# A change to a kernel

A Trainium2 kernel in Tile for eight cores. Each change is traced through the code before it is run; then its result is given, and at the end why.

## The inputs

From the reference program:

~~~python
kernel_name = 'mk_early_fusion_d1_tok_img768_r4_2a2ab4'
~~~

The reference program's inputs, by name, type and shape, before any split over the cores:

~~~text
x: bfloat16 [32, 3, 96, 96]
txt: bfloat16 [32, 128, 192]
L0_tok_ln1_g: bfloat16 [768]
L0_tok_ln1_b: bfloat16 [768]
L0_tok_W_lin: bfloat16 [768, 192]
L0_tok_b_lin: bfloat16 [192]
L0_tok_ln2_g: bfloat16 [192]
L0_tok_ln2_b: bfloat16 [192]
L0_tok_pos_embedding: bfloat16 [1, 37, 192]
L0_tok_cls_token: bfloat16 [1, 1, 192]
L0_attn_Wq: bfloat16 [192, 192]
L0_attn_bq: bfloat16 [192]
L0_attn_Wk: bfloat16 [192, 192]
L0_attn_bk: bfloat16 [192]
L0_attn_Wv: bfloat16 [192, 192]
L0_attn_bv: bfloat16 [192]
L0_ffn_ln1_g: bfloat16 [192]
L0_ffn_ln1_b: bfloat16 [192]
L0_ffn_in_w: bfloat16 [576, 192]
L0_ffn_in_b: bfloat16 [576]
L0_ffn_out_w: bfloat16 [192, 192]
L0_ffn_out_b: bfloat16 [192]
L0_ffn_mlp_w1: bfloat16 [192, 768]
L0_ffn_mlp_b1: bfloat16 [768]
L0_ffn_mlp_w2: bfloat16 [768, 192]
L0_ffn_mlp_b2: bfloat16 [192]
L0_ffn_ln2_g: bfloat16 [192]
L0_ffn_ln2_b: bfloat16 [192]
L0_ffn_gate_w: bfloat16 [4, 192]
L0_ffn_gate_b: bfloat16 [4]
L0_ffn_exp_w1: bfloat16 [4, 192, 768]
L0_ffn_exp_b1: bfloat16 [4, 768]
L0_ffn_exp_w2: bfloat16 [4, 768, 192]
L0_ffn_exp_b2: bfloat16 [4, 192]
~~~

## The kernel

This version passes the check below. Parts that the changes do not touch are left out, as marked.

~~~python
import concourse.bass as bass
import concourse.tile as tile
from concourse import mybir
from concourse.masks import make_identity
from concourse.libnrt import ArmIdentity
from concourse.kernels.custom_comms.operand import get_peer_info
BF = mybir.dt.bfloat16
F32 = mybir.dt.float32
ALU = mybir.AluOpType
ACTF = mybir.ActivationFunctionType
AX = mybir.AxisListType
ET = mybir.EngineType
E = 192
HC = 96
HID = 768
NH = 12
NF = 332
BT = 166
TC = (0, 204)
IC = (128, 167)
BS = (0, 167)
TQ = (0, 37)
IQ = (128, 0)
FC = (0, 204, 128)
EPS = 1e-5
def input_shard_spec():
    ax = ("core_a", "core_b", "hbm")
    return {"x": (ax, None, None, None), "txt": (ax, None, None)}
def dap(t, off, dims):
    a = t[tuple(slice(None) for _ in t.shape)]
    return bass.AP(a.tensor, off, [list(d) for d in dims])
def kernel(tc, ins, outs):
    nc = tc.nc
    out = outs[0]
    I = ins
    V, S, P, T = nc.vector, nc.scalar, nc.gpsimd, nc.tensor
    def cp(eng, o, i):
        if eng is S:
            S.copy(o, i)
        else:
            eng.tensor_copy(o, i)
# ... lines 42 to 46 left out
    ):
# ... lines 48 to 50 left out
        def ps1(g, dt=F32):
            n = 512 if dt == F32 else 1024
            return (PA, PB)[g].tile([128, n], dt, name=f"b{g}", tag=f"b{g}")
        manual = tc.manual_schedule(engines={ET.PE, ET.Activation, ET.DVE, ET.Pool, ET.SP})
        manual.__enter__()
        X = W.tile([112, 4, 64, 16], BF, name="X")
        WL = W.tile([112, 8, E], BF, name="WL")
        lg = W.tile([112, 2, 46], BF, name="lg")
        ht = W.tile([128, 6, E], BF, name="ht")
        warm = W.tile([128, 512], BF, name="warm")
        V.memset(warm[:].bitcast(F32), 0.0)
        actw = W.tile([1, 8], F32, name="actw")
# ... lines 63 to 69 left out
        def keep_warm(n):
            for _ in range(n):
                T.matmul(wps[:], warm[:, 0:128], warm[:], start=True, stop=True)
        keep_warm(20)
        def fill(g, n):
            p_ = ps1(g)
            for _ in range(n):
                T.matmul(p_[:], warm[:, 0:128], warm[:], start=True, stop=True)
        def ldx(eng, c, b):
            dst = X[c * 16:c * 16 + 16, b, 1:37, :].rearrange("p n q -> p (n q)").rearrange("p (f x) -> p f x", f=6)
            eng.dma_start(dst, dap(I["x"], b * 27648 + c * 9216, [[96, 16], [16 * 96, 6], [1, 96]]))
        def ldw(eng, c, hf):
            p0 = hf * 64 + c * 16
            eng.dma_start(WL[p0:p0 + 16, :, :],
                          dap(I["L0_tok_W_lin"], (hf * 24 + c) * E, [[48 * E, 16], [3 * E, 8], [1, E]]))
        SP = nc.sync
        rw = W.tile([1, 4, E], BF, name="rw")
        for k, nm in enumerate(("L0_tok_ln1_g", "L0_tok_ln1_b")):
            P.dma_start(lg[0:48, k, :], dap(I[nm], 0, [[1, 3], [48, 16], [1, 46]]))
        for c in range(3):
            ldw(P, c, 1)
# ... lines 91 to 94 left out
        for b in (2, 3):
            for c in range(3):
                ldx((S, SP)[(3 * b + c) % 2], c, b)
        SP.dma_start(rw[:, 0, :], dap(I["L0_tok_b_lin"], 0, [[E, 1], [1, E]]))
        P.dma_start(ht[:, 0:4, :], I["txt"].rearrange("b t d -> t b d"))
        neghalf = W.tile([128, 8], F32, name="neghalf")
        P.memset(neghalf[:], -0.5)
        ident = W.tile([128, 128], BF, name="ident")
        make_identity(nc, ident[:])
        pos = W.tile([37, E], BF, name="pos")
        SP.dma_start(rw[:, 1, :], dap(I["L0_tok_ln2_g"], 0, [[E, 1], [1, E]]))
        SP.dma_start(rw[:, 2, :], dap(I["L0_tok_ln2_b"], 0, [[E, 1], [1, E]]))
        SP.dma_start(rw[:, 3, :], dap(I["L0_tok_cls_token"], 0, [[E, 1], [1, E]]))
        SP.dma_start(pos[:], dap(I["L0_tok_pos_embedding"], 0, [[E, 37], [1, E]]))
        wA = W.tile([96, 3, 2, 256], BF, name="wA")
        V.memset(wA[:, 1, :, E:256], 0.0)
        for k, n in enumerate("qkv"):
            P.dma_start(wA[:, k, :, 0:E], I[f"L0_attn_W{n}"].rearrange("(c p) d -> p c d", p=96))
        for k, n in enumerate("qk"):
            SP.dma_start(wA[:, k, :, E:E + 1], dap(I[f"L0_attn_b{n}"], 0, [[1, 96], [96, 2], [1, 1]]))
        WvT = W.tile([128, 2, E], BF, name="WvT")
        V.memset(WvT[64:128, 1, :], 0.0)
        SP.dma_start(WvT[64:65, 1, :], dap(I["L0_attn_bv"], 0, [[E, 1], [1, E]]))
        ones = W.tile([128, 128], BF, name="ones")
        V.memset(ones[:], 1.0)
        lnr = W.tile([4, E], BF, name="lnr")
        Win = W.tile([96, 6, E], BF, name="Win")
        Won = W.tile([96, 2, E], BF, name="Won")
        WqkT = W.tile([128, 2, 2, 384], BF, name="WqkT")
        WvT2 = W.tile([128, 2, 12, 17], BF, name="WvT2")
        owT = W.tile([128, 2, E], BF, name="owT")
        gwn = W.tile([4, E], BF, name="gwn")
        gwT = W.tile([128, 2, 4], BF, name="gwT")
        bv = WqkT[64:65, 1, :, :].rearrange("p k (h d) -> p (k h) d", d=32)
        W1 = W.tile([128, 5, 2, HID], BF, name="W1")
        W2 = W.tile([128, 5, 6, E], BF, name="W2")
        MB2 = W.tile([128, E], BF, name="MB2")
        EB2 = W.tile([4, E], BF, name="EB2")
        def late_memsets():
            P.memset(WqkT[:, 1, :, :].bitcast(F32), 0.0)
            P.memset(WqkT[:, 0, :, :].bitcast(F32), 0.0)
            P.memset(bv[:, 12:24, 16:17], 1.0)
            P.memset(WvT2[:], 0.0)
            P.memset(WvT2[64:65, 1, :, 16:17], 1.0)
            P.memset(owT[64:128, 1, :], 0.0)
            P.memset(gwT[64:128, 1, :], 0.0)
            for e in range(5):
                P.memset(W1[64:128, e, 1, :].bitcast(F32), 0.0)
        def late_loads():
            SP.dma_start(Win[:], I["L0_ffn_in_w"].rearrange("(c p) e -> p c e", p=96))
            for k, nm in enumerate(("ln1_g", "ln1_b", "ln2_g", "ln2_b")):
                SP.dma_start(lnr[k:k + 1, :], dap(I["L0_ffn_" + nm], 0, [[E, 1], [1, E]]))
            SP.dma_start(bv[:, :, 0:16], dap(I["L0_ffn_in_b"], 0, [[2 * E, 1], [16, 24], [1, 16]]))
            SP.dma_start(WvT2[64:65, 1, :, 0:16], dap(I["L0_ffn_in_b"], 2 * E, [[E, 1], [16, 12], [1, 16]]))
            SP.dma_start(Won[:], dap(I["L0_ffn_out_w"], 0, [[E, 96], [96 * E, 2], [1, E]]))
            SP.dma_start(owT[64:65, 1, :], dap(I["L0_ffn_out_b"], 0, [[E, 1], [1, E]]))
            SP.dma_start(gwn[:], I["L0_ffn_gate_w"][:, :])
            SP.dma_start(gwT[64:65, 1, :], dap(I["L0_ffn_gate_b"], 0, [[4, 1], [1, 4]]))
            SP.dma_start(W1[:, 0, 0, :], I["L0_ffn_mlp_w1"][0:128, :])
            SP.dma_start(W1[0:64, 0, 1, :], I["L0_ffn_mlp_w1"][128:192, :])
            SP.dma_start(W1[64:65, 0, 1, :], dap(I["L0_ffn_mlp_b1"], 0, [[HID, 1], [1, HID]]))
            SP.dma_start(W2[:, 0, :, :], I["L0_ffn_mlp_w2"].rearrange("(p k) d -> p k d", k=6))
            SP.dma_start(MB2[:], dap(I["L0_ffn_mlp_b2"], 0, [[0, 128], [1, E]]))
            SP.dma_start(EB2[:], I["L0_ffn_exp_b2"][:, :])
            SP.dma_start(W1[64:65, 1:5, 1, :], dap(I["L0_ffn_exp_b1"], 0, [[4 * HID, 1], [HID, 4], [1, HID]]))
            for e in (1, 3):
                SP.dma_start(W1[:, e:e + 2, 0, :], dap(I["L0_ffn_exp_w1"], (e - 1) * E * HID,
                                                       [[HID, 128], [E * HID, 2], [1, HID]]))
                SP.dma_start(W1[0:64, e:e + 2, 1, :], dap(I["L0_ffn_exp_w1"], (e - 1) * E * HID + 128 * HID,
                                                          [[HID, 64], [E * HID, 2], [1, HID]]))
                SP.dma_start(W2[:, e:e + 2, :, :], dap(I["L0_ffn_exp_w2"], (e - 1) * HID * E,
                                                       [[6 * E, 128], [HID * E, 2], [1, 6 * E]]))
        def rstd(ve, n, rows=128):
            r = K.tile([128, 8], F32, name="rstd", tag="rstd", bufs=8)
            P.tensor_tensor(r[0:rows, 0:n], ve, neghalf[0:rows, 0:n], ALU.pow)
            return r
        def stats(srcs, n):
            mv = K.tile([128, 4, 2], F32, name="mv", tag="mv", bufs=8)
            for i, (src, rows) in enumerate(srcs):
                st = K.tile([128, 6], F32, name="st", tag="st", bufs=4)
                V.bn_stats(st[0:rows], src)
                V.bn_aggr(mv[0:rows, i, :], st[0:rows])
            return mv
        xn = W.tile([128, 6, 256], BF, name="xn")
        xnT = [W.tile([128, 2, 384], BF, name=f"xnT{g}") for g in range(2)]
        def xn_stats(i0, n):
            mv = stats([(ht[:, i, :], 128) for i in range(i0, i0 + n)], n)
            ve = K.tile([128, 8], F32, name="ve", tag="ve", bufs=8)
            V.tensor_scalar(ve[:, 0:n], mv[:, 0:n, 1], EPS, None, ALU.add)
            return mv, rstd(ve[:, 0:n], n)
        def xn_norm(i0, n, mv, r):
            for k in range(n):
                V.tensor_scalar(xn[:, i0 + k, 0:E], ht[:, i0 + k, :], mv[:, k, 0:1], r[:, k:k + 1],
                                ALU.subtract, ALU.mult)
        lgf = W.tile([112, 2, 22], F32, name="lgf")
        V.tensor_copy(lgf[0:64], lg[0:64, :, 0:22])
        V.tensor_copy(lgf[64:112], lg[0:48, :, 24:46])
        LB = W.tile([112, 8], BF, name="LB")
# ... lines 193 to 197 left out
        XQ = W.tile([112, 4, 64, 8], BF, name="XQ")
        V.memset(XQ[:, :, 37:64, :], 0.0)
        V.memset(XQ[:, :, 0:1, :], 0.0)
        def shift(g):
            V.tensor_copy(X[64:112, 2 * g:2 * g + 2, 1:37, 0:8], X[0:48, 2 * g:2 * g + 2, 1:37, 8:16])
            S.activation(XQ[:, 2 * g:2 * g + 2, 1:37, :], X[:, 2 * g:2 * g + 2, 1:37, 0:8], ACTF.Square)
        WG = W.tile([112, 8, 200], BF, name="WG")
# ... lines 205 to 211 left out
        perm = W.tile([128, 128], BF, name="perm")
        V.memset(perm[:], 0.0)
        possel = W.tile([37, 128], BF, name="possel")
        V.memset(possel[:], 0.0)
        selrow = W.tile([1, 128], BF, name="selrow")
        V.memset(selrow[:], 0.0)
        selrest = W.tile([1, 128], BF, name="selrest")
# ... lines 219 to 234 left out
        BC = W.tile([128, 2, E], F32, name="BC")
        BIASB, CS = BC[:, 0, :], BC[:, 1, :]
        POSB = W.tile([128, E], BF, name="POSB")
        G2M = W.tile([128, E], BF, name="G2M")
        tk = W.tile([128, 2, E], F32, name="tk")
        sm = W.tile([128, 2, 4], F32, name="sm")
        def patches(g):
            pp = ps1(g)
            xg = X[:, 2 * g:2 * g + 2, :, :].rearrange("p b n q -> p (b n) q")
            xqg = XQ[:, 2 * g:2 * g + 2, :, :].rearrange("p b n q -> p (b n) q")
            for q in range(8):
                T.matmul(pp[:, 0:193], xg[:, :, q], WG[:, q, 0:193], start=q == 0, stop=q == 7)
            for q in range(8):
                T.matmul(pp[:, 193:194], xqg[:, :, q], ones[0:112, 0:1], start=q == 0, stop=q == 7)
            return pp
        def patch_ln(g, pp):
# ... lines 251 to 261 left out
            ve = K.tile([128, 8], F32, name="ve", tag="ve", bufs=8)
# ... lines 263 to 271 left out
        def text_ln():
            mv = K.tile([128, 4, 2], F32, name="mv", tag="mv", bufs=8)
            ve = K.tile([128, 8], F32, name="ve", tag="ve", bufs=8)
            for k in range(2):
                sts = [K.tile([128, 6], F32, name="st", tag="st", bufs=4) for _ in range(2)]
# ... lines 277 to 289 left out
        def run(*gens):
            gens = list(gens)
            while gens:
                for x in list(gens):
                    if next(x, "end") == "end":
                        gens.remove(x)
        pps = [patches(0)]
        for q in range(8):
            T.matmul(pb[:, E:2 * E], ones[0:112, :], WG[:, q, 0:E], start=q == 0, stop=q == 7)
        pps.append(patches(1))
        S.copy(BC[:], pb[:, 0:384].rearrange("p (c d) -> p c d", c=2))
        pe = ps1(0)
        T.matmul(pe[:, 0:E], possel[:], pos[:], start=True, stop=False)
        T.matmul(pe[:, 0:E], selrow[:], rw[:, 3, :], start=False, stop=False)
        T.matmul(pe[:, 0:E], selrest[:], rw[:, 2, :], start=False, stop=True)
        T.matmul(pe[:, 200:200 + E], selrest[:], rw[:, 1, :], start=True, stop=True)
        S.copy(POSB[:], pe[:, 0:E])
        S.copy(G2M[:], pe[:, 200:200 + E])
        c0, c1, tl = patch_ln(0, pps[0]), patch_ln(1, pps[1]), text_ln()
        for x in (c0, tl, c0, tl, c0, c1, tl, c0, c1, c1, tl, c1):
            next(x)
        M1T = W.tile([128, 2, 256], BF, name="M1T")
# ... lines 312 to 320 left out
        def transpose_w(nat, g, evac):
            q = ps1(g, BF)
            qv = q[:, 0:2 * E].rearrange("p (c o) -> p c o", c=2)
            for c in range(2):
                n = 128 - 64 * c
                for oc in range(2):
                    T.transpose(qv[0:n, c, oc * 96:oc * 96 + 96], nat[:, oc, c * 128:c * 128 + n],
                                ident[0:96, 0:96])
            for c in range(2):
                n = 128 - 64 * c
                evac(n, c, qv[0:n, c, :])
        transpose_w(wA[:, 2], 0, lambda n, c, q: S.copy(WvT[0:n, c, :], q))
        late_loads()
        h1T = [W.tile([128, 2, NF], BF, name=f"h1T{g}") for g in range(2)]
        cxT = [W.tile([128, 2, NF], BF, name=f"cxT{g}") for g in range(2)]
        xT = [W.tile([128, 2, NF], BF, name=f"xT{g}") for g in range(2)]
        mT = [W.tile([128, 2, NF], BF, name=f"mT{g}") for g in range(2)]
        xhh = [W.tile([128, 3, 256], BF, name=f"xhh{g}") for g in range(2)]
        cn = [W.tile([128, 3, 256], BF, name=f"cn{g}") for g in range(2)]
        x1 = [W.tile([128, 3, 256], BF, name=f"x1{g}") for g in range(2)]
        xm = [W.tile([128, 3, 256], BF, name=f"xm{g}") for g in range(2)]
        Gs = [W.tile([128, 2, 2, 256], BF, name=f"Gs{g}") for g in range(2)]
        mpad = [W.tile([128, 3, 3, 128], BF, name=f"mpad{g}") for g in range(2)]
        PT = [W.tile([128, 3 * 12 * BT + 40], BF, name=f"PT{g}") for g in range(2)]
        lg8 = [W.tile([128, 3, 8], F32, name=f"lg8{g}") for g in range(2)]
        for g in range(2):
            P.memset(Gs[g][:, :, :, 193:256], 0.0)
        def late_static():
            for g in range(2):
                for t_ in (xhh[g], cn[g], x1[g], xm[g]):
                    P.memset(t_[:, :, E:256], 0.0)
                    P.memset(t_[:, :, E:E + 1], 1.0)
                P.memset(mpad[g][:].bitcast(F32), 0.0)
                P.memset(PT[g][:, 3 * 12 * BT:], 1.0)
                P.memset(PT[g][:, 0:3 * 12 * BT].rearrange("p (a t) -> p a t", t=BT)[:, :, 165:166], 1.0)
                P.memset(lg8[g][:], -3.0e38)
        h2 = [W.tile([128, 3, E], BF, name=f"h2{g}") for g in range(2)]
        def attn1(g):
            ti = (2 * g, 2 * g + 1, 4 + g)
            q = ps1(g, BF)
            qv = q[:, 0:768].rearrange("p (c n) -> p c n", c=2)
            for i in range(2):
                for c in range(2):
                    T.transpose(qv[:, c, i * 128:i * 128 + 128], xn[:, ti[i], c * 128:c * 128 + 128], ident[:])
            S.copy(xnT[g][:, :, 0:256], qv[:, :, 0:256])
            pgs = []
            for b in range(2):
                pg = ps1(g)
                pgv = pg[:, 0:400].rearrange("p (c d) -> p c d", c=2)
                pgs.append(pgv)
            yield
            for b in range(2):
                for jc in range(2):
                    lo = jc * 128
                    T.matmul(pgs[b][:, jc, 0:193], xn[:, ti[b], lo:lo + 128], xn[:, ti[b], 0:193],
                             start=True, stop=False)
                    T.matmul(pgs[b][:, jc, 0:193], xn[64 * b:64 * b + 64, ti[2], lo:lo + 128],
                             xn[64 * b:64 * b + 64, ti[2], 0:193], start=False, stop=True)
                cp((S, (V, S)[g])[b], Gs[g][:, b, :, 0:193], pgs[b][:, :, 0:193])
            for c in range(2):
                T.transpose(qv[:, c, 256:384], xn[:, ti[2], c * 128:c * 128 + 128], ident[:])
            yield
            Hs = K.tile([128, 2, 2, E], BF, name="Hs")
            As = K.tile([128, 2, 2, E], BF, name="As")
            for src, wgt, dst in ((lambda b, c, lo: Gs[g][:, b, c, lo:lo + 128],
                                   lambda b, c: WvT[:, c, :], Hs),
                                  (lambda b, c, lo: M1T[:, c, lo:lo + 128],
                                   lambda b, c: Hs[:, b, c, :], As)):
                for b in range(2):
                    ph = ps1(g)
                    phv = ph[:, 0:384].rearrange("p (c d) -> p c d", c=2)
                    for oc in range(2):
                        for c in range(2):
                            T.matmul(phv[:, oc, :], src(b, c, oc * 128), wgt(b, c),
                                     start=c == 0, stop=c == 1)
                    cp((S, (V, S)[g])[b], dst[:, b], phv)
                if dst is Hs:
                    S.copy(xnT[g][:, :, 256:384], qv[:, :, 256:384])
                yield
            po = ps1(g)
            pov = po[:, 0:384].rearrange("p (b d) -> p b d", b=2)
            for b in range(2):
                for c in range(2):
                    T.matmul(pov[:, b, :], xnT[g][:, c, b * 128:b * 128 + 128], As[:, b, c, :],
                             start=c == 0, stop=c == 1)
            pi = ps1(g)
            for b in range(2):
                for c in range(2):
                    T.matmul(pi[64 * b:64 * b + 64, 0:E],
                             xnT[g][:, c, 256 + 64 * b:256 + 64 * b + 64], As[:, b, c, :],
                             start=c == 0, stop=c == 1)
            V.tensor_tensor(h2[g][:, 0:2, :], ht[:, 2 * g:2 * g + 2, :], pov, ALU.add)
            V.tensor_tensor(h2[g][:, 2, :], ht[:, 4 + g, :], pi[:, 0:E], ALU.add)
            yield
        lncf = W.tile([128, 2, 4], F32, name="lncf")
        P.memset(lncf[64:128, 1, 0:4:2], 1.0)
        P.memset(lncf[64:128, 1, 1:4:2], 0.0)
        def prep2():
            P.tensor_scalar(bv[:, 0:12, 0:16], bv[:, 0:12, 0:16], 0.25, None, ALU.mult)
            def ev(k):
                def f(n, c, q):
                    o = WqkT[0:n, c, k, :].rearrange("p (h d) -> p h d", d=32)[:, :, 0:16]
                    i = q.rearrange("p (h d) -> p h d", d=16)
                    if k == 0:
                        S.activation(o, i, ACTF.Copy, scale=0.25)
                    else:
                        V.tensor_copy(o, i)
                return f
            for k in range(2):
                transpose_w(Win[:, 2 * k:2 * k + 2], 1, ev(k))
                yield
            q = ps1(1, BF)
            for c in range(2):
                n = 128 - 64 * c
                T.transpose(q[0:n, 4 * c:4 * c + 4], gwn[:, c * 128:c * 128 + n], ident[0:4, 0:4])
                T.transpose(q[0:n, 8 + 4 * c:12 + 4 * c], lnr[:, c * 128:c * 128 + n], ident[0:4, 0:4])
            for c in range(2):
                n = 128 - 64 * c
                V.tensor_copy(gwT[0:n, c, :], q[0:n, 4 * c:4 * c + 4])
                V.tensor_copy(lncf[0:n, c, :], q[0:n, 8 + 4 * c:12 + 4 * c])
            yield
            transpose_w(Win[:, 4:6], 1, lambda n, c, q: S.copy(WvT2[0:n, c, :, 0:16],
                                                               q.rearrange("p (h d) -> p h d", d=16)))
            yield
            transpose_w(Won[:], 1, lambda n, c, q: S.copy(owT[0:n, c, :], q))
            yield
        xr = [W.tile([128, 3, E], BF, name=f"xr{g}") for g in range(2)]
        h2c = [W.tile([76, E], BF, name=f"h2c{g}") for g in range(2)]
        QT = [W.tile([128, 3, NF], BF, name=f"QT{g}") for g in range(2)]
        KT = [W.tile([128, 3, NF], BF, name=f"KT{g}") for g in range(2)]
        KM = [W.tile([128, 4, 3, NF], BF, name=f"KM{g}") for g in range(2)]
        rmask = W.tile([128, 4], F32, name="rmask")
        P.memset(rmask[:], 0.0)
        for j in range(4):
            P.memset(rmask[32 * j:32 * j + 32, j:j + 1], 1.0)
        QM = [W.tile([128, 3, NF], BF, name=f"QM{g}") for g in range(2)]
        V2 = [W.tile([128, 3, 204], BF, name=f"V2{g}") for g in range(2)]
        def ln_a(g):
            mv = stats([(h2[g][:, i, :], 128) for i in range(3)], 3)
            ve = K.tile([128, 8], F32, name="ve", tag="ve", bufs=8)
            V.tensor_scalar(ve[:, 3:6], mv[:, 0:3, 1], 1.0 + EPS, EPS * EPS, ALU.mult, ALU.add)
            r = rstd(ve[:, 3:6], 3)
            V.tensor_scalar(ve[:, 0:3], mv[:, 0:3, 1], EPS, None, ALU.add)
            mvs[g] = mv, ve
            yield
            if g == 1:
                nmr = K.tile([128, 3], F32, name="nmr")
                V.scalar_tensor_tensor(nmr[:], mv[:, 0:3, 0], -1.0, r[:, 0:3], ALU.mult, ALU.mult)
            for i in (0, 2, 1):
                if g == 1:
                    S.activation(xhh[g][:, i, 0:E], h2[g][:, i, :], ACTF.Identity, scale=r[:, i:i + 1],
                                 bias=nmr[:, i:i + 1])
                else:
                    V.tensor_scalar(xhh[g][:, i, 0:E], h2[g][:, i, :], mv[:, i, 0:1], r[:, i:i + 1],
                                    ALU.subtract, ALU.mult)
            yield
            for c in range(2):
                q = ps1(g, BF)
                for i in (0, 2, 1):
                    T.transpose(q[:, FC[i]:FC[i] + 128], xhh[g][:, i, c * 128:c * 128 + 128],
                                perm[:] if i == 2 else ident[:])
                S.activation(h1T[g][:, c, :], q[:, 0:NF], ACTF.Identity, scale=lncf[:, c, 0:1],
                             bias=lncf[:, c, 1:2])
            yield
        mvs = {}
        def residual(g, mv, ve):
            r = rstd(ve[:, 0:3], 3)
            for i in range(3):
                P.tensor_scalar(xr[g][:, i, :], h2[g][:, i, :], mv[:, i, 0:1], r[:, i:i + 1],
                                ALU.subtract, ALU.mult)
        def qkv(g):
            for k in (1, 0):
                for m in range(3):
                    p_ = ps1(g)
                    for c in range(2):
                        T.matmul(p_[:, 0:NF], WqkT[:, c, k, m * 128:m * 128 + 128],
                                 h1T[g][:, c, 0:NF], start=c == 0, stop=c == 1)
                    cp(V if g == 0 and k == 1 and m != 1 else S, (QT, KT)[k][g][:, m, :], p_[:, 0:NF])
                    yield
                if k == 1:
                    for j in range(4):
                        if g == 1 and j > 1:
                            S.activation(KM[g][:, j], KT[g][:], ACTF.Copy, scale=rmask[:, j:j + 1])
                        else:
                            V.tensor_scalar(KM[g][:, j], KT[g][:], rmask[:, j:j + 1], None, ALU.mult)
            wv = [WvT2[:, c, :, :].rearrange("p h d -> p (h d)") for c in range(2)]
            p_ = ps1(g)
            for b in range(2):
                for c in range(2):
                    T.matmul(p_[:, b * 204:b * 204 + 204], h1T[g][:, c, TC[b]:TC[b] + 128], wv[c],
                             start=c == 0, stop=c == 1)
            S.copy(V2[g][:, 0:2, :], p_[:, 0:408].rearrange("p (b d) -> p b d", b=2))
            yield
            p_ = ps1(g)
            for b in range(2):
                for c in range(2):
                    T.matmul(p_[64 * b:64 * b + 64, 0:204],
                             h1T[g][:, c, IC[b]:IC[b] + 64], wv[c],
                             start=c == 0, stop=c == 1)
            S.copy(V2[g][:, 2, :], p_[:, 0:204])
            yield
        rows = (128, 128, 76)
        ptv = [PT[g][:, 0:3 * 12 * BT].rearrange("p (i j m t) -> p i j m t", i=3, j=4, m=3) for g in range(2)]
        def unit(g, prob, i, j):
            p_ = ps1(g)
            km = KM[g][:, j]
            mms = []
            for m in range(3):
                o = p_[:, m * 165:m * 165 + 165]
                q = (QM[g] if prob else QT[g])[:, m, :]
                w, r = (km[:, m, :], q) if prob else (q, km[:, m, :])
                if i < 2:
                    mms.append(lambda o=o, w=w, r=r: T.matmul(o, w[:, TC[i]:TC[i] + 128], r[:, BS[i]:BS[i] + 165],
                                                              start=True, stop=True))
                else:
                    for b in range(2):
                        mms.append(lambda o=o, w=w, r=r, b=b: T.matmul(
                            o[64 * b:64 * b + 64, :], w[:, IC[b]:IC[b] + 64], r[:, BS[b]:BS[b] + 165],
                            start=True, stop=True))
            pv = p_[:, 0:495].rearrange("p (m t) -> p m t", m=3)
            def post():
                if prob:
                    S.activation(ptv[g][:, i, j, :, 0:165], pv, ACTF.Exp)
                else:
                    V.tensor_reduce(mpad[g][:].rearrange("p i m (j d) -> p i j m d", d=32)[:, i, j, :, 16],
                                    pv, AX.X, ALU.max, negate=True)
            return mms, post
        def emit(*units):
            for u in units:
                mms, post = unit(*u)
                for f in mms:
                    f()
                post()
        def smax(g, i):
            q = ps1(g, BF)
            qv = q[:, 0:384].rearrange("p (m n) -> p m n", m=3)
            for m in range(3):
                T.transpose(qv[:, m, :], mpad[g][:, i, m, :], perm[:] if i == 2 else ident[:])
            n, lo = rows[i], FC[i]
            V.tensor_tensor(QM[g][:, :, lo:lo + n], QT[g][:, :, lo:lo + n], qv[:, :, 0:n], ALU.add)
        def pt(g, r0, r1, i, hd, lo, n):
            off = ((i * 4 + hd % 4) * 3 + hd // 4) * BT + lo
            return PT[g][r0:r1, off:off + n]
        def pv_(g):
            cT = [ps1(g), ps1(g)]
            cI = ps1(g)
            for b in range(2):
                for hd in range(NH):
                    T.matmul(cT[b][:, hd * 17:hd * 17 + 17], pt(g, 0, 128, b, hd, TQ[b], 128),
                             V2[g][:, b, hd * 17:hd * 17 + 17], start=hd == 0, stop=False,
                             skip_group_check=True)
            yield
            for b in range(2):
                for hd in range(NH):
                    T.matmul(cI[64 * b:64 * b + 64, hd * 17:hd * 17 + 17], pt(g, 0, 128, b, hd, IQ[b], 64),
                             V2[g][:, b, hd * 17:hd * 17 + 17], start=hd == 0, stop=False,
                             skip_group_check=True)
            yield
            for hd in range(NH):
                for b in range(2):
                    T.matmul(cT[b][:, hd * 17:hd * 17 + 17],
                             pt(g, 64 * b, 64 * b + 37, 2, hd, TQ[b], 128),
                             V2[g][64 * b:64 * b + 37, 2, hd * 17:hd * 17 + 17],
                             start=False, stop=True, skip_group_check=True)
            yield
            for hd in range(NH):
                for b in range(2):
                    T.matmul(cI[64 * b:64 * b + 64, hd * 17:hd * 17 + 17],
                             pt(g, 64 * b, 64 * b + 37, 2, hd, IQ[b], 64),
                             V2[g][64 * b:64 * b + 37, 2, hd * 17:hd * 17 + 17],
                             start=False, stop=True, skip_group_check=True)
            yield
            rc = K.tile([128, 36], F32, name="rc")
            for i, src in ((0, cT[0]), (1, cT[1]), (2, cI)):
                sv = src[:, 0:204].rearrange("p (h d) -> p h d", d=17)
                V.reciprocal(rc[:, 12 * i:12 * i + 12], sv[:, :, 16])
                V.tensor_tensor(cn[g][:, i, 0:E].rearrange("p (h d) -> p h d", d=16), sv[:, :, 0:16],
                                rc[:, 12 * i:12 * i + 12].rearrange("p (h o) -> p h o", o=1).to_broadcast([128, 12, 16]),
                                ALU.mult)
            yield
            q = ps1(g, BF)
            qv = q[:, 0:2 * NF].rearrange("p (c n) -> p c n", c=2)
            for i in (0, 2, 1):
                for c in range(2):
                    T.transpose(qv[:, c, FC[i]:FC[i] + 128], cn[g][:, i, c * 128:c * 128 + 128],
                                perm[:] if i == 2 else ident[:])
            V.tensor_copy(cxT[g][:], qv)
            yield
            po = ps1(g)
            pov = po[:, 0:384].rearrange("p (b d) -> p b d", b=2)
            for b in range(2):
                for c in range(2):
                    T.matmul(pov[:, b, :], cxT[g][:, c, TC[b]:TC[b] + 128], owT[:, c, :],
                             start=c == 0, stop=c == 1)
            V.tensor_tensor(x1[g][:, 0:2, 0:E], xr[g][:, 0:2, :], pov, ALU.add)
            po = ps1(g)
            for c in range(2):
                T.matmul(po[0:76, 0:E], cxT[g][:, c, 128:204], owT[:, c, :],
                         start=c == 0, stop=False)
            T.matmul(po[0:76, 0:E], sel, xr[g][:, 2, :], start=False, stop=True)
            T.matmul(po[0:76, 200:200 + E], sel, h2[g][:, 2, :], start=True, stop=True)
            V.tensor_copy(x1[g][0:76, 2, 0:E], po[0:76, 0:E])
            V.tensor_copy(h2c[g][:], po[0:76, 200:200 + E])
            yield
        xb = [W.tile([128, 3, E], BF, name=f"xb{g}") for g in range(2)]
        x2 = [W.tile([128, 3, E], BF, name=f"x2{g}") for g in range(2)]
        acc = [W.tile([128, 3, E], F32, name=f"acc{g}") for g in range(2)]
        og = [W.tile([128, 3, E], BF, name=f"og{g}") for g in range(2)]
        def to_T(g, src, evac):
            for c in range(2):
                q = ps1(g, BF)
                for i in range(3):
                    T.transpose(q[:, FC[i]:FC[i] + rows[i]], src[0:rows[i], i, c * 128:c * 128 + 128],
                                ident[0:rows[i], 0:rows[i]])
                evac(c, q[:, 0:NF])
        hids = {}
        def ffn_w1(g, src, e):
            hd = K.tile([128, 6, NF], BF, name="hid", tag=f"hid{g}", bufs=2)
            hids[g, e] = hd
            w = W1[:, e, :, :].rearrange("p c (n k) -> p c n k", k=6)
            for m in range(6):
                p_ = ps1(g)
                for c in range(2):
                    T.matmul(p_[:, 0:NF], w[:, c, :, m], src[:, c, :],
                             start=c == 0, stop=c == 1)
                S.activation(hd[:, m, :], p_[:, 0:NF], ACTF.Gelu)
                yield
        def ffn_w2(g, e):
            hd = hids[g, e]
            pT = ps1(g)
            pI = ps1(g)
            for i in range(3):
                o = pT[:, i * E:i * E + E] if i < 2 else pI[0:76, 0:E]
                for k in range(6):
                    T.matmul(o, hd[:, k, FC[i]:FC[i] + rows[i]], W2[:, e, k, :], start=k == 0, stop=k == 5)
            return pT, pI
        def mlp_in(g):
            to_T(g, x1[g], lambda c, q: V.tensor_copy(xT[g][:, c, :], q))
            P.tensor_tensor(xb[g][:, 0:2, :], x1[g][:, 0:2, 0:E],
                            MB2[:].rearrange("p (o d) -> p o d", o=1).to_broadcast([128, 2, E]), ALU.add)
            P.tensor_tensor(xb[g][0:76, 2, :], x1[g][0:76, 2, 0:E], MB2[0:76], ALU.add)
        def mlp_out(g):
            pT, pI = ffn_w2(g, 0)
            V.tensor_tensor(x2[g][:, 0:2, :], xb[g][:, 0:2, :],
                            pT[:, 0:384].rearrange("p (b d) -> p b d", b=2), ALU.add)
            V.tensor_tensor(x2[g][0:76, 2, :], xb[g][0:76, 2, :], pI[0:76, 0:E], ALU.add)
        def acc_init(g):
            P.tensor_tensor(acc[g][:, 0:2, :], x2[g][:, 0:2, :], h2[g][:, 0:2, :], ALU.add)
            P.tensor_tensor(acc[g][0:76, 2, :], x2[g][0:76, 2, :], h2c[g][:], ALU.add)
        comb = [W.tile([128, 3, 4], F32, name=f"comb{g}") for g in range(2)]
        cbT = [W.tile([4, 3, 128], BF, name=f"cbT{g}") for g in range(2)]
        def gate_ln(g):
            mv = stats([(x2[g][0:rows[i], i, :], rows[i]) for i in range(3)], 3)
            ve = K.tile([128, 8], F32, name="ve", tag="ve", bufs=8)
            r = K.tile([128, 8], F32, name="rstd", tag="rstd", bufs=8)
            for lo, n, rr in ((0, 2, 128), (2, 1, 76)):
                V.tensor_scalar(ve[0:rr, lo:lo + n], mv[0:rr, lo:lo + n, 1], EPS, None, ALU.add)
                P.tensor_tensor(r[0:rr, lo:lo + n], ve[0:rr, lo:lo + n], neghalf[0:rr, 0:n], ALU.pow)
            for i in range(3):
                V.tensor_scalar(xm[g][0:rows[i], i, 0:E], x2[g][0:rows[i], i, :], mv[0:rows[i], i, 0:1],
                                r[0:rows[i], i:i + 1], ALU.subtract, ALU.mult)
            acc_init(g)
            yield
            to_T(g, xm[g], lambda c, q: V.tensor_scalar(mT[g][:, c, :], q, lncf[:, c, 2:3], lncf[:, c, 3:4],
                                                     ALU.mult, ALU.add))
            yield
        def gate(g):
            pl = ps1(g)
            for i in range(3):
                for c in range(2):
                    T.matmul(pl[0:rows[i], 4 * i:4 * i + 4], mT[g][:, c, FC[i]:FC[i] + rows[i]],
                             gwT[:, c, :], start=c == 0, stop=c == 1)
            V.tensor_copy(lg8[g][:, 0:2, 0:4], pl[:, 0:8].rearrange("p (i n) -> p i n", i=2))
            V.tensor_copy(lg8[g][0:76, 2, 0:4], pl[0:76, 8:12])
            m8 = K.tile([128, 3, 8], F32, name="m8")
            for i in range(3):
                V.max(m8[:, i, :], lg8[g][:, i, :])
            L = lg8[g][:, :, 0:4]
            d = K.tile([128, 3], F32, name="dd")
            V.tensor_tensor(d[:], m8[:, :, 0], m8[:, :, 1], ALU.subtract)
            th = K.tile([128, 3], F32, name="th")
            S.activation(th[:], d[:], ACTF.Tanh, scale=0.5)
            eq = K.tile([128, 3, 4], F32, name="eq")
            se = K.tile([128, 3, 4], F32, name="se")
            V.tensor_tensor(eq[:], L, m8[:, :, 0:1].to_broadcast([128, 3, 4]), ALU.is_equal)
            V.tensor_scalar(eq[:], eq[:], 0.5, None, ALU.subtract)
            V.tensor_tensor(se[:], L, m8[:, :, 1:2].to_broadcast([128, 3, 4]), ALU.is_ge)
            V.tensor_tensor(eq[:], eq[:], th[:].rearrange("p (i o) -> p i o", o=1).to_broadcast([128, 3, 4]),
                            ALU.mult)
            V.scalar_tensor_tensor(comb[g][:], eq[:], 0.5, se[:], ALU.add, ALU.mult)
            cb = K.tile([128, 3, 4], BF, name="cb")
            V.tensor_copy(cb[:], comb[g][:])
            yield
            q = ps1(g, BF)
            for i in range(3):
                T.transpose(q[0:4, i * 128:i * 128 + rows[i]], cb[0:rows[i], i, :], ident[0:rows[i], 0:rows[i]])
            V.tensor_copy(cbT[g][:, 0:2, :], q[0:4, 0:256].rearrange("p (i n) -> p i n", i=2))
            V.tensor_copy(cbT[g][:, 2, 0:76], q[0:4, 256:332])
            yield
            pT, pI = ps1(g), ps1(g)
            for i in range(3):
                o = pT[:, i * E:i * E + E] if i < 2 else pI[0:76, 0:E]
                T.matmul(o, cbT[g][:, i, 0:rows[i]], EB2[:], start=True, stop=True)
            V.tensor_tensor(acc[g][:, 0:2, :], acc[g][:, 0:2, :],
                            pT[:, 0:384].rearrange("p (b d) -> p b d", b=2), ALU.add)
            V.tensor_tensor(acc[g][0:76, 2, :], acc[g][0:76, 2, :], pI[0:76, 0:E], ALU.add)
            yield
        def expert_out(g, e):
            pT, pI = ffn_w2(g, e)
            dst = og if e == 4 else acc
            for i in range(3):
                src = pT[:, i * E:i * E + E] if i < 2 else pI[0:76, 0:E]
                V.scalar_tensor_tensor(dst[g][0:rows[i], i, :], src, comb[g][0:rows[i], i, e - 1:e],
                                       acc[g][0:rows[i], i, :], ALU.mult, ALU.add)
        amap = {a.logical: a.pa for a in (ArmIdentity(k, n=128) for k in range(128))}
        def rowsof(t, g, part):
            if part in (0, 1):
                return [(t.rearrange("(t d) -> t d", d=E), og[g][:, part, :])]
            img = [(t[b, 0:37 * E].rearrange("(t d) -> t d", d=E), og[g][39 * b:39 * b + 37, 2, :]) for b in range(2)]
            if part == 2:
                return img
            return [(t[:, 37 * E:].rearrange("b (t d) -> t b d", d=E), og[g][:, 0:2, :])] + img
        of = out.rearrange("(q g b) t d -> g q b (t d)", q=8, g=2)
# ... lines 744 to 763 left out
        def last_two():
            for i in range(3):
                for e in (3, 4):
                    p_ = ps1(1)
                    o = p_[0:rows[i], 0:E]
                    for k in range(6):
                        T.matmul(o, hids[1, e][:, k, FC[i]:FC[i] + rows[i]], W2[:, e, k, :], start=k == 0, stop=k == 5)
                    V.scalar_tensor_tensor((acc, og)[e == 4][1][0:rows[i], i, :], o, comb[1][0:rows[i], i, e - 1:e],
                                           acc[1][0:rows[i], i, :], ALU.mult, ALU.add)
                yield
# ... lines 774 to 808 left out
        P0, P1 = ([(g, 1, i, j) for i, j in porder] for g in range(2))
# ... lines 810 to 843 left out
        emit(S1[10], P0[10])
        emit(S1[11], P0[11])
        residual(0, *mvs[0])
        residual(1, *mvs[1])
        pv0, pv1 = pv_(0), pv_(1)
        emit(P1[0])
        next(pv0)
        emit(P1[1])
        smax(1, 1)
        next(pv0)
        emit(P1[2])
        next(pv0)
        emit(P1[3])
        next(pv0)
        next(pv0)
        emit(P1[4])
        emit(P1[5])
        next(pv0)
        emit(P1[6])
        emit(P1[7])
        next(pv0)
        emit(P1[8])
        emit(P1[9])
        mlp_in(0)
        emit(P1[10])
        emit(P1[11])
        w = ffn_w1(0, xT[0], 0)
        for k in range(4):
            next(w)
        for k in range(5):
            next(pv1)
        run(w)
        mlp_out(0)
        next(pv1)
        next(pv1)
        gl0, gl1 = gate_ln(0), gate_ln(1)
        g0, g1 = gate(0), gate(1)
        mlp_in(1)
        next(gl0)
        run(ffn_w1(1, xT[1], 0))
# ... lines 884 to 917 left out
~~~

## The check

Each version is built for the chip and then run in the instruction-level simulator with its race detector on. The run must end, and the outputs must be finite and agree with the reference within bounds. A version can fail by a data race, a semaphore race, a deadlock, NaN or inf, wrong values, a read of memory that it has not written, or a refusal by the build. The simulator fills memory that was never written with NaN and refuses most reads of bytes that still belong to an earlier tile. Tile gives a tile its slot at its first write; tiles of one tag take their slots in the order in which the code first writes them, while other ready work may be reordered; a deadlock over slots is found when the kernel is built. The race detector takes semaphore waits and drains, with what follows from them, as order. Queue order serves between TensorE's matmuls and transposes, except in the row-tile case below; on another engine it does not order a compute instruction's write after an earlier compute instruction's read, whatever the distance. It also counts as data races, when nothing orders them, two engines on one PSUM bank and 32-partition quadrant, reads included; two matmuls from different row tiles of one tiling mode into one bank and quadrant; and two Pool instructions in which different Q7 cores both read or both write the same 16 partitions, the cores being counted from each operand's start partition. A wait on an engine's compute instruction covers its earlier compute instructions. Most reads of SBUF or PSUM bytes last written under another tensor's name are refused, padding included.

## Change 1, to the kernel above

~~~diff
--- before.py
+++ after.py
@@ -121,8 +121,9 @@
         Win = W.tile([96, 6, E], BF, name="Win")
         Won = W.tile([96, 2, E], BF, name="Won")
         WqkT = W.tile([128, 2, 2, 384], BF, name="WqkT")
-        WvT2 = W.tile([128, 2, 12, 17], BF, name="WvT2")
-        owT = W.tile([128, 2, E], BF, name="owT")
+        WvT2 = W.tile([128, 2, E], BF, name="WvT2")
+        WonP = W.tile([96, 2, 12, 32], BF, name="WonP")
+        owT = W.tile([128, 3, E], BF, name="owT")
         gwn = W.tile([4, E], BF, name="gwn")
         gwT = W.tile([128, 2, 4], BF, name="gwT")
         bv = WqkT[64:65, 1, :, :].rearrange("p k (h d) -> p (k h) d", d=32)
@@ -134,9 +135,8 @@
             P.memset(WqkT[:, 1, :, :].bitcast(F32), 0.0)
             P.memset(WqkT[:, 0, :, :].bitcast(F32), 0.0)
             P.memset(bv[:, 12:24, 16:17], 1.0)
-            P.memset(WvT2[:], 0.0)
-            P.memset(WvT2[64:65, 1, :, 16:17], 1.0)
-            P.memset(owT[64:128, 1, :], 0.0)
+            P.memset(WvT2[64:128, 1, :], 0.0)
+            P.memset(WonP[:].bitcast(F32), 0.0)
             P.memset(gwT[64:128, 1, :], 0.0)
             for e in range(5):
                 P.memset(W1[64:128, e, 1, :].bitcast(F32), 0.0)
@@ -145,9 +145,8 @@
             for k, nm in enumerate(("ln1_g", "ln1_b", "ln2_g", "ln2_b")):
                 SP.dma_start(lnr[k:k + 1, :], dap(I["L0_ffn_" + nm], 0, [[E, 1], [1, E]]))
             SP.dma_start(bv[:, :, 0:16], dap(I["L0_ffn_in_b"], 0, [[2 * E, 1], [16, 24], [1, 16]]))
-            SP.dma_start(WvT2[64:65, 1, :, 0:16], dap(I["L0_ffn_in_b"], 2 * E, [[E, 1], [16, 12], [1, 16]]))
+            SP.dma_start(WvT2[64:65, 1, :], dap(I["L0_ffn_in_b"], 2 * E, [[E, 1], [1, E]]))
             SP.dma_start(Won[:], dap(I["L0_ffn_out_w"], 0, [[E, 96], [96 * E, 2], [1, E]]))
-            SP.dma_start(owT[64:65, 1, :], dap(I["L0_ffn_out_b"], 0, [[E, 1], [1, E]]))
             SP.dma_start(gwn[:], I["L0_ffn_gate_w"][:, :])
             SP.dma_start(gwT[64:65, 1, :], dap(I["L0_ffn_gate_b"], 0, [[4, 1], [1, 4]]))
             SP.dma_start(W1[:, 0, 0, :], I["L0_ffn_mlp_w1"][0:128, :])
@@ -332,27 +331,28 @@
         transpose_w(wA[:, 2], 0, lambda n, c, q: S.copy(WvT[0:n, c, :], q))
         late_loads()
         h1T = [W.tile([128, 2, NF], BF, name=f"h1T{g}") for g in range(2)]
-        cxT = [W.tile([128, 2, NF], BF, name=f"cxT{g}") for g in range(2)]
+        cxT = [W.tile([128, 3, 334], BF, name=f"cxT{g}") for g in range(2)]
         xT = [W.tile([128, 2, NF], BF, name=f"xT{g}") for g in range(2)]
         mT = [W.tile([128, 2, NF], BF, name=f"mT{g}") for g in range(2)]
         xhh = [W.tile([128, 3, 256], BF, name=f"xhh{g}") for g in range(2)]
-        cn = [W.tile([128, 3, 256], BF, name=f"cn{g}") for g in range(2)]
         x1 = [W.tile([128, 3, 256], BF, name=f"x1{g}") for g in range(2)]
         xm = [W.tile([128, 3, 256], BF, name=f"xm{g}") for g in range(2)]
         Gs = [W.tile([128, 2, 2, 256], BF, name=f"Gs{g}") for g in range(2)]
         mpad = [W.tile([128, 3, 3, 128], BF, name=f"mpad{g}") for g in range(2)]
-        PT = [W.tile([128, 3 * 12 * BT + 40], BF, name=f"PT{g}") for g in range(2)]
+        PT = [W.tile([128, 3 * 12 * BT], BF, name=f"PT{g}") for g in range(2)]
+        V2 = [W.tile([128, 3, 12, 32], BF, name=f"V2{g}") for g in range(2)]
         lg8 = [W.tile([128, 3, 8], F32, name=f"lg8{g}") for g in range(2)]
         for g in range(2):
             P.memset(Gs[g][:, :, :, 193:256], 0.0)
         def late_static():
             for g in range(2):
-                for t_ in (xhh[g], cn[g], x1[g], xm[g]):
+                for t_ in (xhh[g], x1[g], xm[g]):
                     P.memset(t_[:, :, E:256], 0.0)
                     P.memset(t_[:, :, E:E + 1], 1.0)
                 P.memset(mpad[g][:].bitcast(F32), 0.0)
-                P.memset(PT[g][:, 3 * 12 * BT:], 1.0)
-                P.memset(PT[g][:, 0:3 * 12 * BT].rearrange("p (a t) -> p a t", t=BT)[:, :, 165:166], 1.0)
+                P.memset(V2[g][:].rearrange("p i h d -> p (i h d)").bitcast(F32), 0.0)
+                P.memset(V2[g][:, :, :, 16:17], 1.0)
+                P.memset(cxT[g][:, :, 165:167], 0.0)
                 P.memset(lg8[g][:], -3.0e38)
         h2 = [W.tile([128, 3, E], BF, name=f"h2{g}") for g in range(2)]
         def attn1(g):
@@ -439,10 +439,18 @@
                 V.tensor_copy(gwT[0:n, c, :], q[0:n, 4 * c:4 * c + 4])
                 V.tensor_copy(lncf[0:n, c, :], q[0:n, 8 + 4 * c:12 + 4 * c])
             yield
-            transpose_w(Win[:, 4:6], 1, lambda n, c, q: S.copy(WvT2[0:n, c, :, 0:16],
-                                                               q.rearrange("p (h d) -> p h d", d=16)))
-            yield
-            transpose_w(Won[:], 1, lambda n, c, q: S.copy(owT[0:n, c, :], q))
+            transpose_w(Win[:, 4:6], 1, lambda n, c, q: S.copy(WvT2[0:n, c, :], q))
+            yield
+            P.tensor_copy(WonP[:].rearrange("p o h d -> p (o h) d")[:, :, 0:16],
+                          Won[:].rearrange("p o (h d) -> p (o h) d", d=16))
+            q = ps1(1, BF)
+            qv = q[:, 0:3 * E].rearrange("p (m o) -> p m o", m=3)
+            for m in range(3):
+                for oc in range(2):
+                    T.transpose(qv[:, m, oc * 96:oc * 96 + 96],
+                                WonP[:, oc, 4 * m:4 * m + 4, :].rearrange("p h d -> p (h d)"), ident[0:96, 0:96])
+            S.copy(owT[:], qv)
+            SP.dma_start(owT[16:17, 0, :], dap(I["L0_ffn_out_b"], 0, [[E, 1], [1, E]]))
             yield
         xr = [W.tile([128, 3, E], BF, name=f"xr{g}") for g in range(2)]
         h2c = [W.tile([76, E], BF, name=f"h2c{g}") for g in range(2)]
@@ -454,7 +462,6 @@
         for j in range(4):
             P.memset(rmask[32 * j:32 * j + 32, j:j + 1], 1.0)
         QM = [W.tile([128, 3, NF], BF, name=f"QM{g}") for g in range(2)]
-        V2 = [W.tile([128, 3, 204], BF, name=f"V2{g}") for g in range(2)]
         def ln_a(g):
             mv = stats([(h2[g][:, i, :], 128) for i in range(3)], 3)
             ve = K.tile([128, 8], F32, name="ve", tag="ve", bufs=8)
@@ -503,21 +510,20 @@
                             S.activation(KM[g][:, j], KT[g][:], ACTF.Copy, scale=rmask[:, j:j + 1])
                         else:
                             V.tensor_scalar(KM[g][:, j], KT[g][:], rmask[:, j:j + 1], None, ALU.mult)
-            wv = [WvT2[:, c, :, :].rearrange("p h d -> p (h d)") for c in range(2)]
             p_ = ps1(g)
             for b in range(2):
                 for c in range(2):
-                    T.matmul(p_[:, b * 204:b * 204 + 204], h1T[g][:, c, TC[b]:TC[b] + 128], wv[c],
+                    T.matmul(p_[:, b * E:b * E + E], h1T[g][:, c, TC[b]:TC[b] + 128], WvT2[:, c, :],
                              start=c == 0, stop=c == 1)
-            S.copy(V2[g][:, 0:2, :], p_[:, 0:408].rearrange("p (b d) -> p b d", b=2))
+            S.copy(V2[g][:, 0:2, :, 0:16].rearrange("p b h d -> p (b h) d"),
+                   p_[:, 0:2 * E].rearrange("p (h d) -> p h d", d=16))
             yield
             p_ = ps1(g)
             for b in range(2):
                 for c in range(2):
-                    T.matmul(p_[64 * b:64 * b + 64, 0:204],
-                             h1T[g][:, c, IC[b]:IC[b] + 64], wv[c],
+                    T.matmul(p_[64 * b:64 * b + 64, 0:E], h1T[g][:, c, IC[b]:IC[b] + 64], WvT2[:, c, :],
                              start=c == 0, stop=c == 1)
-            S.copy(V2[g][:, 2, :], p_[:, 0:204])
+            S.copy(V2[g][:, 2, :, 0:16], p_[:, 0:E].rearrange("p (h d) -> p h d", d=16))
             yield
         rows = (128, 128, 76)
         ptv = [PT[g][:, 0:3 * 12 * BT].rearrange("p (i j m t) -> p i j m t", i=3, j=4, m=3) for g in range(2)]
@@ -558,65 +564,33 @@
                 T.transpose(qv[:, m, :], mpad[g][:, i, m, :], perm[:] if i == 2 else ident[:])
             n, lo = rows[i], FC[i]
             V.tensor_tensor(QM[g][:, :, lo:lo + n], QT[g][:, :, lo:lo + n], qv[:, :, 0:n], ALU.add)
-        def pt(g, r0, r1, i, hd, lo, n):
-            off = ((i * 4 + hd % 4) * 3 + hd // 4) * BT + lo
-            return PT[g][r0:r1, off:off + n]
+        def two(t):
+            return t[:, 0:2 * 167].rearrange("p (b t) -> p b t", t=167)[:, :, 0:165]
         def pv_(g):
-            cT = [ps1(g), ps1(g)]
-            cI = ps1(g)
-            for b in range(2):
-                for hd in range(NH):
-                    T.matmul(cT[b][:, hd * 17:hd * 17 + 17], pt(g, 0, 128, b, hd, TQ[b], 128),
-                             V2[g][:, b, hd * 17:hd * 17 + 17], start=hd == 0, stop=False,
-                             skip_group_check=True)
-            yield
-            for b in range(2):
-                for hd in range(NH):
-                    T.matmul(cI[64 * b:64 * b + 64, hd * 17:hd * 17 + 17], pt(g, 0, 128, b, hd, IQ[b], 64),
-                             V2[g][:, b, hd * 17:hd * 17 + 17], start=hd == 0, stop=False,
-                             skip_group_check=True)
-            yield
-            for hd in range(NH):
-                for b in range(2):
-                    T.matmul(cT[b][:, hd * 17:hd * 17 + 17],
-                             pt(g, 64 * b, 64 * b + 37, 2, hd, TQ[b], 128),
-                             V2[g][64 * b:64 * b + 37, 2, hd * 17:hd * 17 + 17],
-                             start=False, stop=True, skip_group_check=True)
-            yield
-            for hd in range(NH):
-                for b in range(2):
-                    T.matmul(cI[64 * b:64 * b + 64, hd * 17:hd * 17 + 17],
-                             pt(g, 64 * b, 64 * b + 37, 2, hd, IQ[b], 64),
-                             V2[g][64 * b:64 * b + 37, 2, hd * 17:hd * 17 + 17],
-                             start=False, stop=True, skip_group_check=True)
-            yield
-            rc = K.tile([128, 36], F32, name="rc")
-            for i, src in ((0, cT[0]), (1, cT[1]), (2, cI)):
-                sv = src[:, 0:204].rearrange("p (h d) -> p h d", d=17)
-                V.reciprocal(rc[:, 12 * i:12 * i + 12], sv[:, :, 16])
-                V.tensor_tensor(cn[g][:, i, 0:E].rearrange("p (h d) -> p h d", d=16), sv[:, :, 0:16],
-                                rc[:, 12 * i:12 * i + 12].rearrange("p (h o) -> p h o", o=1).to_broadcast([128, 12, 16]),
-                                ALU.mult)
-            yield
-            q = ps1(g, BF)
-            qv = q[:, 0:2 * NF].rearrange("p (c n) -> p c n", c=2)
-            for i in (0, 2, 1):
-                for c in range(2):
-                    T.transpose(qv[:, c, FC[i]:FC[i] + 128], cn[g][:, i, c * 128:c * 128 + 128],
-                                perm[:] if i == 2 else ident[:])
-            V.tensor_copy(cxT[g][:], qv)
-            yield
+            for m in range(3):
+                ctx, den = ps1(g), ps1(g)
+                for i in range(4):
+                    b = i % 2
+                    lo, hi, tile_ = (0, 128, b) if i < 2 else (64 * b, 64 * b + 37, 2)
+                    for dst in (ctx, den):
+                        for j in range(4):
+                            w = V2[g][lo:hi, tile_, 4 * m + j, :] if dst is ctx else ones[lo:hi, 0:32]
+                            T.matmul(dst[32 * j:32 * j + 32, BS[b]:BS[b] + 165], w, ptv[g][lo:hi, tile_, j, m, 0:165],
+                                     start=i == 0, stop=i > 1, tile_position=(lo, 32 * j), skip_group_check=True)
+                rc = K.tile([128, 334], F32, name="rc", tag="rc", bufs=2)
+                V.reciprocal(two(rc), two(den))
+                V.tensor_tensor(two(cxT[g][:, m, :]), two(ctx), two(rc), ALU.mult)
+                yield
             po = ps1(g)
             pov = po[:, 0:384].rearrange("p (b d) -> p b d", b=2)
             for b in range(2):
-                for c in range(2):
-                    T.matmul(pov[:, b, :], cxT[g][:, c, TC[b]:TC[b] + 128], owT[:, c, :],
-                             start=c == 0, stop=c == 1)
+                for m in range(3):
+                    T.matmul(pov[:, b, :], cxT[g][:, m, TC[b]:TC[b] + 128], owT[:, m, :],
+                             start=m == 0, stop=m == 2)
             V.tensor_tensor(x1[g][:, 0:2, 0:E], xr[g][:, 0:2, :], pov, ALU.add)
             po = ps1(g)
-            for c in range(2):
-                T.matmul(po[0:76, 0:E], cxT[g][:, c, 128:204], owT[:, c, :],
-                         start=c == 0, stop=False)
+            for m in range(3):
+                T.matmul(po[0:76, 0:E], cxT[g][:, m, 128:204], owT[:, m, :], start=m == 0, stop=False)
             T.matmul(po[0:76, 0:E], sel, xr[g][:, 2, :], start=False, stop=True)
             T.matmul(po[0:76, 200:200 + E], sel, h2[g][:, 2, :], start=True, stop=True)
             V.tensor_copy(x1[g][0:76, 2, 0:E], po[0:76, 0:E])
@@ -847,34 +821,30 @@
         residual(1, *mvs[1])
         pv0, pv1 = pv_(0), pv_(1)
         emit(P1[0])
+        emit(P1[1])
         next(pv0)
-        emit(P1[1])
         smax(1, 1)
-        next(pv0)
         emit(P1[2])
         next(pv0)
         emit(P1[3])
-        next(pv0)
         next(pv0)
         emit(P1[4])
         emit(P1[5])
         next(pv0)
         emit(P1[6])
         emit(P1[7])
-        next(pv0)
         emit(P1[8])
+        mlp_in(0)
         emit(P1[9])
-        mlp_in(0)
         emit(P1[10])
         emit(P1[11])
         w = ffn_w1(0, xT[0], 0)
         for k in range(4):
             next(w)
-        for k in range(5):
+        for k in range(3):
             next(pv1)
         run(w)
         mlp_out(0)
-        next(pv1)
         next(pv1)
         gl0, gl1 = gate_ln(0), gate_ln(1)
         g0, g1 = gate(0), gate(1)
~~~

### Trace

1. The diff, hunk by hunk.
- Weights: `WvT2` becomes `[128, 2, E]`, `WonP` `[96, 2, 12, 32]` is new, `owT` becomes `[128, 3, E]`.
- `late_memsets`: zeroes `WvT2[64:128, 1, :]` and all of `WonP`; drops the `owT` pad.
- `late_loads`: the v bias goes to `WvT2[64:65, 1, :]`; the load of the out bias is removed here.
- Work tiles: `cxT` `[128, 3, 334]`, `cn` gone, `PT` loses 40 columns, `V2` `[128, 3, 12, 32]` moved up.
- `late_static`: `V2` gets zeros and ones at index 16, `cxT` gets zeros in columns 165:167.
- `prep2`: padded Won, six transposes into one PSUM tile, copy to `owT`, then a bias DMA to row 16.
- `qkv`: V products of width E, evacuated into `V2[..., 0:16]`.
- `pv_`: `pt` is removed, `two` is added, new matmuls with `tile_position=(lo, 32 * j)` go into `ctx` and `den` (tag `b{g}`), with tag `rc` at bufs 2.
- Main order: fewer `next` calls for `pv0` and `pv1`.

2. `WvT2`. Rows 0:128 of c=0 and 0:64 of c=1 come from `S.copy(WvT2[0:n, c, :], q)`. Rows 64:128 of c=1 come from the memset, and row 64 then from the DMA. The matmul reads all 128 rows, so nothing unwritten is read. The bias row meets the h1T row held at 1 through `lncf[64:128, 1, 1:4:2]` and the `xhh` pad. This closes.

3. `WonP` and `owT`. The memset covers `WonP`; the Pool copy fills d 0:16 of each head. Both start at partition 0, so each Q7 core keeps to its own partitions. Each transpose input is `[96, 128]` (4 heads of 32) and its output is `qv[:, m, oc*96:oc*96+96]` on 128 partitions. The tile uses 576 of its 1024 BF columns, 1152 bytes, inside one bank. `S.copy(owT[:], qv)` writes all of `owT`. The DMA to row 16 of m=0 follows it as a write after a write on a tracked tile. Rows 32j+16 are otherwise zero from the pad. This is consistent.

4. `V2`. The memset view has 36 × 32 = 1152 BF elements, an even count for the F32 bitcast. Ones go to index 16, and `qkv` writes 0:16 only. In `V2[g][:, 0:2, :, 0:16].rearrange("p b h d -> p (b h) d")` the b step is 384 = 12 × 32, so the merge is regular. The PSUM side is 24 × 16 = 384 columns. The call site of `late_static` is in an omitted part, so its position is not judged.

5. Arithmetic of `pv_`. For m=0, j=0, the output `ctx[0:32, ...]` is V2 (32 columns) against `ptv[..., 0:165]`: rows 0..15 context, row 16 the sum of the weights, the rest 0. `den` with `ones[lo:hi, 0:32]` holds that sum on all 32 rows. The quotient in row 16 is therefore 1, which carries the out bias through `owT[16, 0]`. Finite and right.

6. Coverage of columns. `BS = (0, 167)`, so matmuls write 0:165 and 167:332. `two` views 0:334 as 2 × 167 and takes 165 of each: exactly those columns. `cxT` columns 165:167 come from the memset. The readers take 0:128, 204:332 and 128:204, all written. The two pad rows at 165 and 166 are zeros, matching the 39-row step in `og[g][39 * b:39 * b + 37, 2, :]`. No NaN enters here.

7. Accumulation flags. i=0 has start and clears the bank on quadrant j. i=1 (b=1, columns 167:332) has start=False and finds its bits clear, so it overwrites. i=2 adds to columns 0:165, i=3 to 167:332. By the Trainium skill's PSUM page a `first_mm` clears only the written quadrants of the bank, so j=1's start does not disturb j=0's sums. The flags are sound.

8. Are the tile positions legal? The row start `lo` equals the start partition of both operands, and the column start 32j equals the output's start partition. i=0 and i=1 take 128 rows by 32 columns. i=2 has K=37 from partition 0, and i=3 has K=37 from partition 64. Since 37 exceeds 32, both need a 64-row tile: (0, 32j) and (64, 32j). Starts 0 and 64 fit that size. Nothing printed calls for a refusal.

9. Do different row tiles meet in one bank and quadrant? For m=0 the issue order from i=2 is: `ctx` j=0..3 at (0, 32j), `den` j=0..3 at (0, 32j), then i=3 `ctx` j=0..3 at (64, 32j), `den` j=0..3 at (64, 32j). Take j=0. i=2 writes `ctx[0:32, 0:165]` from row tile 0, and i=3 writes `ctx[0:32, 167:332]` from row tile 64. `ctx` is a single `ps1(g)` tile of 512 F32 columns, one bank of 2 KiB. Same bank, same quadrant, same tiling mode (64 × 32), different row tiles. Disjoint columns do not separate them, because the rule is by bank and quadrant.

10. Does anything order that pair? Between them stand seven TensorE matmuls, and no other engine touches `ctx` until `V.tensor_tensor(two(cxT[g][:, m, :]), two(ctx), ...)`. i=3 reads the same kinds of inputs (`V2`, `PT`) and needs nothing made after i=2. No wait between them covers the i=2 write. Tile leaves two TensorE instructions to queue order, and the check says queue order does not serve across row tiles. The Trainium skill's PSUM page says such writes raise a collision or give silently wrong sums, and that software must synchronise them. The removed code kept these halves apart: `cT[b]` gave each row tile its own bank, and `cI[64 * b:64 * b + 64]` its own quadrants. In `attn1`, `pgs[b]` likewise gives each its own bank. The suspicion stands, with the same pair in `den`, for every j, m=0..2 and both g.

11. Do the 128-row matmuls add to it? i=1 and i=2 are of different tiling modes (128 × 32 and 64 × 32), which the stated rule does not name. The finding does not depend on them.

12. Remaining places. `pv_` yields 3 + 1 = 4 times. `pv0` is advanced after P1[1], P1[2], P1[3] and P1[5], four times, before `mlp_in(0)` reads `x1[0]`. `pv1` is advanced 3 + 1 times, before `mlp_in(1)`. `pv1` starts after `emit(P1[11])`, so its PT is issued. P1[1] stood before `smax(1, 1)` already. `pv_` now holds two PSUM tiles at once where it held three, which does not raise slot pressure. The SBUF total cannot be formed; growth is a few KiB, partly paid back by `cn` and `PT`.

13. Weighing. The values, coverage, shapes and yield counts hold. The one fault is the pair of unordered matmuls from row tiles 0 and 64 into one bank and quadrant, present on every schedule from the first `next(pv0)`. No build fault shows in the printed lines. The forecast is that the race detector reports a PSUM data race in `pv_`.

Verdict before the run: it fails with a data race (chance of passing: 5 in 100).

### Result

The version failed with a data race.

~~~text
concourse.bass_interp.WorkerRaceCondition: Worker process crashed during simulation: 1 (exit code 1), 2 (exit code 1), 3 (exit code 1), 4 (exit code 1), 5 (exit code 1), 6 (exit code 1), 7 (exit code 1), 8 (exit code 1)
Worker 1 raised bass_rust.PsumBankConflict: PSUM bank conflict (core 0): PE WRITE(b0_1116) and the earlier PE WRITE(b0_1116) both use PSUM bank 0, partitions 0-31, and nothing orders them: the earlier instruction is PE instruction #876 and engine PE is only synchronized with PE instructions through #830. PSUM collision: two Tensor Engine matmuls from different row tiles (stationary operands at SBUF partitions 0 and 64, tiling mode 64x32) write the same PSUM bank quadrant (partitions 0-31 and 0-31) without ordering. The PE array runs different row tiles of one tiling mode concurrently; on trn2  [cut]
Prior Instruction I-1134 :  PE Matmult out=[dt.float32@b0_1116_set:[[512, 32], [1, 165]]] in=[dt.bfloat16@PT0_466_set+3984:[[5976, 37], [1, 165]], dt.bfloat16@V20_468_set+768:[[1152, 37], [1, 32]]] start_tensor_calc=False stop_tensor_calc=True tile_size=(64, 32) tile_position=(0, 0) ldweights=False  layer=timed_kernel
Current Instruction I-1142 :  PE Matmult out=[dt.float32@b0_1116_set+167:[[512, 32], [1, 165]]] in=[dt.bfloat16@PT0_466_set+386448:[[5976, 37], [1, 165]], dt.bfloat16@V20_468_set+74496:[[1152, 37], [1, 32]]] start_tensor_calc=False stop_tensor_calc=True tile_size=(64, 32) tile_position=(64, 0) ldweights=False  layer=timed_kernel
Prior Instruction Traceback:
File "kernel.py", line 825, in kernel
next(pv0)
File "kernel.py", line 578, in pv_
T.matmul(dst[32 * j:32 * j + 32, BS[b]:BS[b] + 165], w, ptv[g][lo:hi, tile_, j, m, 0:165],
~~~

## Trying a fix

Step 9 found this pair and step 10 the missing order. The two `PE WRITE(b0_1116)` instructions are its i=2 and i=3 `ctx` matmuls for m=0, j=0: `tile_position` (0, 0) and (64, 0), columns from 0 and 167, partitions 0-31. The message is cut after "on trn2".

~~~diff
--- before.py
+++ after.py
@@ -565,20 +565,21 @@
             n, lo = rows[i], FC[i]
             V.tensor_tensor(QM[g][:, :, lo:lo + n], QT[g][:, :, lo:lo + n], qv[:, :, 0:n], ALU.add)
-        def two(t):
-            return t[:, 0:2 * 167].rearrange("p (b t) -> p b t", t=167)[:, :, 0:165]
         def pv_(g):
             for m in range(3):
-                ctx, den = ps1(g), ps1(g)
+                cd = [ps1(g), ps1(g)]
                 for i in range(4):
                     b = i % 2
                     lo, hi, tile_ = (0, 128, b) if i < 2 else (64 * b, 64 * b + 37, 2)
-                    for dst in (ctx, den):
+                    for k in range(2):
                         for j in range(4):
-                            w = V2[g][lo:hi, tile_, 4 * m + j, :] if dst is ctx else ones[lo:hi, 0:32]
-                            T.matmul(dst[32 * j:32 * j + 32, BS[b]:BS[b] + 165], w, ptv[g][lo:hi, tile_, j, m, 0:165],
-                                     start=i == 0, stop=i > 1, tile_position=(lo, 32 * j), skip_group_check=True)
+                            w = V2[g][lo:hi, tile_, 4 * m + j, :] if k == 0 else ones[lo:hi, 0:32]
+                            T.matmul(cd[b][32 * j:32 * j + 32, BS[k]:BS[k] + 165], w, ptv[g][lo:hi, tile_, j, m, 0:165],
+                                     start=i < 2 and k == 0, stop=i > 1, tile_position=(lo, 32 * j),
+                                     skip_group_check=True)
                 rc = K.tile([128, 334], F32, name="rc", tag="rc", bufs=2)
-                V.reciprocal(two(rc), two(den))
-                V.tensor_tensor(two(cxT[g][:, m, :]), two(ctx), two(rc), ALU.mult)
+                for b in range(2):
+                    V.reciprocal(rc[:, BS[b]:BS[b] + 165], cd[b][:, 167:332])
+                    V.tensor_tensor(cxT[g][:, m, BS[b]:BS[b] + 165], cd[b][:, 0:165], rc[:, BS[b]:BS[b] + 165],
+                                    ALU.mult)
                 yield
             po = ps1(g)
~~~

Each PSUM tile now belongs to one b, so `cd[0]` sees 64-row matmuls only from row tile 0 and `cd[1]` only from row tile 64. Context and sums share a bank in disjoint columns; one start per quadrant, on the context matmul issued first, leaves the sum's bits clear, so it overwrites. Two tiles remain live and column 332 fits 512. The remaining risk is a fault hidden behind the first, such as in SBUF space, the left-out lines or the bounds. Chance of passing: 85 in 100.

The patched version passed the check.

The run confirms that the pair is gone and that flags, columns and build hold with context and sums of one image in one bank; it was not made on a chip. The patch cures the fault: the 64-row tiles at 0 and 64 write different banks and may still overlap, with no wait added between them. It gives up the joint evacuation: each m now takes two reciprocals and two multiplies, where `two` took one of each.

## Why change 1 failed

The deciding rule stands in the check and on the Trainium skill's PSUM page: two matmuls from different row tiles of one tiling mode must not meet unordered in one bank and quadrant, and disjoint columns do not help.

In the kernel before the change, `cT[b]` gave each row tile its own bank and `cI[64 * b:64 * b + 64, ...]` its own quadrants.

The hazard is real on a chip: the PSUM page measured error 1004 for such pairs at 4 or more fp32 columns, and these have 165.

The trace in hindsight. The forecast was right. Step 9 decided it by walking the issue order to the i=2 and i=3 writes into one `ctx` tile, and step 10 showed that nothing orders them. Its count of seven matmuls between agrees with I-1134 and I-1142.

Step 2 is loose in a detail: it has the row held at 1 through `lncf[64:128, 1, 1:4:2]` and the `xhh` pad. That slice is the bias, memset to 0.0, and only leaves the 1 unchanged; the scale of 1.0, which the step does not name, is in `0:4:2`, and the 1 itself comes from the pad that it does name, `t_[:, :, E:E + 1]` with `t_` as `xhh[g]`.

The message confirms step 8's 64-row tile: the build accepted tile_size=(64, 32) for K=37.

Step 4 left open the call site of `late_static`, which is not printed, and step 12 could not form the SBUF total. The patched version moves neither and passed, so both hold there.

To carry over. When matmuls are repacked into shared PSUM tiles, list for each bank and 32-partition quadrant the row start of every writer. Two different row tiles of one tiling mode there need separate banks, separate quadrants, a real wait or an explicit drain, even with disjoint columns.
